# Six windowed-attention layers, run twice around a linear-attention block

A Trainium2 kernel in raw Bass, and a series of changes to it. Each change is traced through the code, then its result is given.

The kernel runs six transformer layers twice over 2048 tokens, with a linear-attention block between the two passes. Attention goes through a software pipeline in `step`: sixteen chunks of 128 tokens and four stages, so that step i projects chunk i, turns and scores chunk i-1, applies softmax to chunk i-2 and weighs values and projects out for chunk i-3. PE runs all matmuls and transposes into PSUM, ACT copies out of PSUM and takes exponentials, the vector engine does norms, softmax arithmetic and residuals, Pool rotates queries and keys, and SP issues the weight and `V2` loads. Each engine has its own program, and only counting semaphores order them; `c(k)` is the count that belongs to chunk i+k-1, running on across layers.

## The inputs

The reference program's inputs, by name, type and shape:

~~~text
L0_attn_x: float32 [1, 2048, 128]
L0_attn_norm1_g: float32 [128]
L0_attn_norm1_b: float32 [128]
L0_attn_qkv_w: float32 [384, 128]
L0_attn_proj_w: float32 [128, 128]
L0_attn_proj_b: float32 [128]
L0_attn_norm2_g: float32 [128]
L0_attn_norm2_b: float32 [128]
L0_attn_fc1_w: float32 [512, 128]
L0_attn_fc1_b: float32 [512]
L0_attn_fc2_w: float32 [128, 512]
L0_attn_fc2_b: float32 [128]
L0_ffn_Wqkv: float32 [6, 128, 3072]
L0_ffn_q_scale: float32 [6, 64]
L0_ffn_k_scale: float32 [6, 64]
L0_ffn_Wo: float32 [6, 1024, 128]
L0_ffn_ln_g: float32 [6, 128]
L0_ffn_ln_b: float32 [6, 128]
L0_ffn_W1: float32 [6, 128, 682]
L0_ffn_b1: float32 [6, 682]
L0_ffn_W2: float32 [6, 341, 128]
L0_ffn_b2: float32 [6, 128]
~~~

## The kernel

This version passes the check below. Parts that the changes do not touch are left out, as marked.

~~~python
from contextlib import ExitStack
import numpy as np
import concourse.bass as bass
from concourse import mybir
F32 = mybir.dt.float32
F32R = mybir.dt.float32r
BF16 = mybir.dt.bfloat16
I32 = mybir.dt.int32
ALU = mybir.AluOpType
ACT = mybir.ActivationFunctionType
AX = mybir.AxisListType
P = 128
NTOK = 2048
CH = 16
GT = 512
NG = NTOK // GT
DEPTH = 6
HEADS = 16
DH = 64
NP_ = HEADS // 2
WIN = 32
NW = P // WIN
DI = 341
FT = [(0, 114), (114, 114), (228, 113)]
MH = 8
EPS = 1e-5
QK_SCALE = 8.0
MASKED = -1.0e30
RSQRT_MAGIC = float(0x5F3759DF)
RSQRT_UNIT = 1.5
RAW, TQ, TK, SB, OB = 0, 2, 3, 4, 6
CEN, VAR, RB, YB = 0, 1, 1, 7
HB = (4, 5, 2, 3)
S_G, S_B, S_B2, S_B1A, S_B1G, NSMALL = 0, 1, 2, 3, 6, 9
M_G1, M_B1, M_PB, M_G2, M_B2, M_FC2B, M_FC1B, NMSMALL = 0, 1, 2, 3, 4, 5, 6, 10
def shape_constants():
# ... lines 37 to 44 left out
    rot = np.concatenate(
        [RSQRT_UNIT * np.concatenate([cos, cos, -sin, sin], 1) * np.tile(s, 4) for s in (scale, 1.0 / scale)], 1)
    rot = rot.astype(np.float32).reshape(CH, P, 4 * DH).transpose(1, 0, 2)
    to_next = np.tile(base ** (P / (WIN // 2)), 4).astype(np.float32).reshape(P, 1)
# ... lines 49 to 62 left out
def build(nc, a, out):
    ctx = ExitStack()
    with ctx:
        def sb(name, shape, dt=F32):
            return ctx.enter_context(nc.sbuf_tensor(name, shape, dt))
        def sem(name):
            return ctx.enter_context(nc.semaphore(name))
        XR = sb("XR", [P, NTOK])
        XA = sb("XA", [P, NTOK + 1])
        XB = sb("XB", [P, NTOK + 1])
        ROT = sb("ROT", [P, CH, 4 * DH])
        NEXT = sb("NEXT", [P, 1])
        MASKF = sb("MASKF", [P, 2, 2 * WIN])
        MASK = sb("MASK", [P, 2, 2 * WIN], BF16)
        EYE = sb("EYE", [P, P])
        EYEB = sb("EYEB", [P, P], BF16)
        CENTER = sb("CENTER", [P, P])
        BLOCKS = sb("BLOCKS", [P, P])
        SPREAD = sb("SPREAD", [P, P])
        MEAN = sb("MEAN", [P, 1])
        WH = sb("WH", [P, 3 * HEADS * DH], F32R)
        WL = sb("WL", [P, 3 * HEADS * DH], F32R)
        WO = sb("WO", [P, NP_, P])
        QKS = sb("QKS", [P, 4 * DH])
        W1 = sb("W1", [P, 2 * DI])
        W2 = sb("W2", [P, 3, P])
        SMALL = sb("SMALL", [P, NSMALL])
        XH = sb("XH", [P, 2, P], F32R)
        XL = sb("XL", [P, 2, P], F32R)
        RAWQK = sb("RAWQK", [P, 2, HEADS, DH])
        SQ = sb("SQ", [P, 2, HEADS, DH])
        SS = sb("SS", [P, 2 * HEADS])
        NX = sb("NX", [P, 2 * HEADS])
        NU = sb("NU", [P, 2 * HEADS])
        RN = sb("RN", [P, 2, HEADS])
        TAB = sb("TAB", [P, 4 * DH])
        QN = sb("QN", [P, 2, HEADS, DH])
        U = sb("U", [P, 2, HEADS, DH])
        V = sb("V", [P, 2, HEADS, DH])
        QT = sb("QT", [P, 2, NP_, P])
        KT = sb("KT", [P, 2, NP_, WIN + P])
        MX = sb("MX", [P, HEADS])
        SM = sb("SM", [P, HEADS, 2 * WIN])
        SUM = sb("SUM", [P, HEADS])
        PR = sb("PR", [P, HEADS, 2 * WIN])
        PT = sb("PT", [P, NP_, P])
        VS = sb("VS", [P, 2, HEADS * DH])
        V2 = sb("V2", [P, 2, NW, NP_ * DH])
        OT = sb("OT", [P, NP_, P])
        XF = sb("XF", [P, GT])
        D2 = RAWQK[:, 0, 0:8, :].rearrange("p a b -> p (a b)")
        DG = RAWQK[:, 0, 8:16, :].rearrange("p a b -> p (a b)")
        DIAG = RAWQK[:, 1, 0:8, :].rearrange("p a b -> p (a b)")
        V4 = sb("V4", [P, 4])
        NX4 = sb("NX4", [P, 4])
        NU4 = sb("NU4", [P, 4])
        R4 = sb("R4", [P, 4])
        XN = sb("XN", [P, NG, GT])
        gb_ = QT[:, :, :, :].rearrange("p a b c -> p (a b c)")
        ht_ = KT[:, :, :, :].rearrange("p a b c -> p (a b c)")
        GB = gb_[:, 0:3 * GT].rearrange("p (i t) -> p i t", t=GT)
        HT = ht_[:, 0:4 * GT].rearrange("p (i t) -> p i t", t=GT)
        W_IN = [U[:, 0], U[:, 1], V[:, 0]]
        W_IN = [w.rearrange("p a b -> p (a b)") for w in W_IN]
# ... lines 127 to 129 left out
        DIAGM = v_flat[:, 2 * GT:4 * GT].rearrange("p (g t) -> p g t", t=GT)
        HTM = (HT, DG4)
        XIO = QN[:, :, :, :].rearrange("p a b c -> p (a b c)").rearrange("p (c d) -> p c d", d=P)
        WQM = sb("WQM", [P, P])
        WKVM = sb("WKVM", [P, 2 * P])
        PROJ = sb("PROJ", [P, P])
        FC1 = sb("FC1", [P, 4 * P])
        FC2 = sb("FC2", [P, 4, P])
        MSMALL = sb("MSMALL", [P, NMSMALL])
        QB = QT[:, :, :, :].rearrange("p a b c -> p (a b c)")
        EL = SQ[:, :, :, :].rearrange("p a b c -> p (a b c)").rearrange("p (g t) -> p g t", t=GT)
        K4 = SM[:, :, :].rearrange("p a b -> p (a b)")[:, 0:GT].rearrange("p (j d) -> p j d", d=P)
        VX = sb("VX", [P, 4, P + 1])
        KVM = PR[:, 0:2, :].rearrange("p a b -> p (a b)")
        KSM = PR[:, 2:4, :].rearrange("p a b -> p (a b)")
        KS1 = sb("KS1", [P, 1])
        PS = ctx.enter_context(nc.psum_tensor("PS", [P, 8, 512], F32))
        consts = sem("consts"); init = sem("init"); cast = sem("cast")
        attn_w = sem("attn_w"); ffn_w = sem("ffn_w"); mid_w = sem("mid_w")
        w_in = sem("w_in"); w_high = sem("w_high"); w_split = sem("w_split"); xs_high = sem("xs_high"); xs_ready = sem("xs_ready"); tab_ready = sem("tab_ready")
        raw_q = sem("raw_q"); raw_k = sem("raw_k"); raw_v = sem("raw_v")
        sq_q = sem("sq_q"); sq_k = sem("sq_k"); v_evac = sem("v_evac")
        cp_q = sem("cp_q"); cp_k = sem("cp_k"); ptev0 = sem("ptev0"); raw_v0 = sem("raw_v0"); v0_evac = sem("v0_evac")
        qn_ready = sem("qn_ready"); u_q = sem("u_q"); u_k = sem("u_k"); rot_q = sem("rot_q"); vv_ready = sem("vv_ready"); rot_ready = sem("rot_ready")
        t0_ready = sem("t0_ready"); t1_ready = sem("t1_ready")
        tevq = sem("tevq"); tevq1 = sem("tevq1"); tev0 = sem("tev0"); tev1 = sem("tev1"); halo_ready = sem("halo_ready")
        s_ready = sem("s_ready"); sm_ready = sem("sm_ready"); e_ready = sem("e_ready")
        pn_ready = sem("pn_ready")
        pt_ready = sem("pt_ready"); ptev = sem("ptev")
        v2_even = sem("v2_even"); v2_odd = sem("v2_odd")
        o_ready = sem("o_ready"); otev = sem("otev"); wo_ready = sem("wo_ready"); xb_ready = sem("xb_ready")
        xa_ready = sem("xa_ready")
        xf_ready = sem("xf_ready"); cen_ready = sem("cen_ready"); d2_ready = sem("d2_ready")
        dg_ready = sem("dg_ready"); var_ready = sem("var_ready"); r4_ready = sem("r4_ready")
# ... lines 164 to 173 left out
        my_ready = sem("my_ready"); xr_mid = sem("xr_mid"); xr_half = sem("xr_half")
        o_t = sem("o_t"); o_c = sem("o_c"); stored = sem("stored")
        def val(eng, x):
            return x if isinstance(x, int) else eng.snap(x)
        def lncount(inv):
            return 1 + 4 * DEPTH * inv
        A_DMAS, W_DMAS, F_DMAS, V2_DMAS = 3, 2, 4, 16
        V2_INC = 16 * V2_DMAS
        def split(ap):
            return ap.rearrange("p (r j) d -> p r j d", r=2)
        def paired(ap):
            return ap.rearrange("p (j r) d -> p r j d", r=2)
        def per_dim(ap, n):
            return ap.unsqueeze(1).unsqueeze(1).broadcast_to([P, 2, NP_, n])
        def rep(ap, shape, axis):
            return ap.unsqueeze(axis).broadcast_to(shape)
        def stages(i):
            if not isinstance(i, int):
                return True, True, True, True
            return i < CH, 1 <= i <= CH, 2 <= i <= CH + 1, 3 <= i <= CH + 2
        def past(i, n):
            return not isinstance(i, int) or i >= n
# ... lines 196 to 200 left out
                def count(k):
                    if k not in kept:
                        kept[k] = val(eng, start + k)
                    return kept[k]
# ... lines 205 to 208 left out
                    def v2_at(pairs):
                        return val(eng, lay * (CH // 2 * V2_INC) + (inv * DEPTH * CH // 2 + pairs) * V2_INC)
# ... lines 211 to 247 left out
        def _(pe):
# ... lines 249 to 256 left out
            def ln_center(v, rhs, ready, value):
                pe.wait_ge(ready, value)
                pe.wait_ge(dg_ready, v)
                pe.matmul(PS[:, CEN, :], CENTER[:, :], rhs, start=True, stop=True).then_inc(cen_ready, 1)
            def ln_var(v):
                pe.wait_ge(d2_ready, v + 1)
                pe.wait_ge(ln_done, v)
                for j in range(4):
                    mm = pe.matmul(PS[:, VAR, j:j + 1], D2[:, j * P:(j + 1) * P], MEAN[:, :], start=True, stop=True)
                mm.then_inc(var_ready, 1)
            def ln_spread(v):
                pe.wait_ge(diag_ready, v + 1)
                pe.matmul(PS[:, RB, :], SPREAD[:, :], DIAG, start=True, stop=True).then_inc(rb_ready, 1)
            def norm_all(b, rhs, ready, values):
                def variance(g):
# ... lines 272 to 275 left out
                    for j in range(4):
                        mm = pe.matmul(PS[:, VAR, 4 * g + j:4 * g + j + 1], D2M[:, n % 2, j * P:(j + 1) * P],
                                       MEAN[:, :], start=True, stop=True)
                    mm.then_inc(m_var, 1)
                for g in range(NG):
                    n = 4 * b + g
# ... lines 282 to 294 left out
            def attn_start(inv, lay):
                pe.wait_ge(w_split, val(pe, lay * 3 + (inv * DEPTH + 1) * 3))
                pe.wait_ge(attn_w, val(pe, lay * (16 * A_DMAS) + (inv * DEPTH + 1) * 16 * A_DMAS))
            def project(part, p, b):
                w = slice((2 * part + b) * 512, (2 * part + b + 1) * 512)
                o = PS[:, RAW + b, :]
                pe.matmul(o, XH[:, p, :], WH[:, w], start=True, stop=False)
                pe.matmul(o, XL[:, p, :], WH[:, w], start=False, stop=False)
                return pe.matmul(o, XH[:, p, :], WL[:, w], start=False, stop=True)
            def turn(src, pairs):
                for n, (bank, pair) in enumerate(pairs):
                    at = (n % 4) * P
                    mm = pe.matmul(PS[:, bank, at:at + P], src(pair), EYE[:, :], is_transpose=True, start=True,
                                   stop=True, skip_group_check=True)
                return mm
            both = [(TQ + h // 4, h) for h in range(NP_)]
            def turn_qk(g, parts=range(2)):
                for qk in parts:
                    mm = turn(lambda h: V[:, qk, 2 * h:2 * h + 2, :].rearrange("p r d -> p (r d)"),
                              [(TQ + qk, 4 * g + j) for j in range(4)])
                return mm
            def score(q, heads):
                for j in heads:
                    for w in range(NW):
                        for r in range(2):
                            mm = pe.matmul(PS[WIN * w:WIN * (w + 1), SB + r, j * 2 * WIN:(j + 1) * 2 * WIN],
                                           QT[DH * r:DH * (r + 1), q, j, WIN * w:WIN * (w + 1)],
                                           KT[DH * r:DH * (r + 1), q, j, WIN * w:WIN * (w + 2)],
                                           start=False, stop=True, skip_group_check=True)
                return mm
            def weigh(p, pairs):
                for j in pairs:
                    for w in range(NW):
                        for r in range(2):
                            at = (j % 4) * P + WIN * w
                            mm = pe.matmul(PS[DH * r:DH * (r + 1), OB + j // 4, at:at + WIN],
                                           V2[DH * r:DH * (r + 1), p, w, j * DH:(j + 1) * DH],
                                           PT[DH * r:DH * (r + 1), j, WIN * w:WIN * (w + 1)],
                                           start=True, stop=True, skip_group_check=True)
                return mm
            def step(p, i, c, v2, within=None, part=None):
                if part is not None:
                    pe.wait_ge((xs_ready, cp_q, cp_k)[part], c(1))
                    mm = project(part, p, 0)
                    if part == 2:
                        mm.then_inc(raw_v0, 1)
                    project(part, p, 1).then_inc((raw_q, raw_k, raw_v)[part], 1)
                    return
# ... lines 343 to 357 left out
                if d:
                    weigh(q, range(6, 8)).then_inc(o_ready, 1)
                if within and not cc:
                    within()
                if cc:
                    score(p, range(4, 6))
                if a:
                    pe.wait_ge(cp_q, c(1))
                    project(1, p, 0)
                if a:
                    project(1, p, 1).then_inc(raw_k, 1)
                if cc:
                    score(p, range(6, 8)).then_inc(s_ready, 1)
                if d:
                    pe.wait_ge(otev, c(-2))
                    for h in range(NP_):
                        mm = pe.matmul(PS[:, OB, 0:P], WO[:, h, :], OT[:, h, :], start=(h == 0), stop=(h == NP_ - 1))
                    mm.then_inc(wo_ready, 1)
                if within and cc:
                    within()
# ... lines 378 to 382 left out
                if a:
                    pe.wait_ge(cp_k, c(1))
                    project(2, p, 0).then_inc(raw_v0, 1)
                if b:
                    pe.wait_ge(halo_ready, c(0))
                    if past(i, 2):
                        pe.wait_ge(sm_ready, c(-1))
                    for r in range(2):
                        pe.matmul(PS[:, SB + r, :], EYEB[:, :],
                                  rep(MASK[:, 1 if isinstance(i, int) and i == 1 else 0, :], [P, NP_, 2 * WIN], 1),
                                  start=True, stop=False, skip_group_check=True)
                    pe.wait_ge(tevq, c(0))
                    turn_qk(1, [0])
                    pe.wait_ge(tev0, c(0))
                    turn_qk(1, [1]).then_inc(t1_ready, 1)
                    score(q, range(0, 2))
                if cc:
                    pe.wait_ge(pn_ready, c(-1))
                    pe.wait_ge(v2_odd if p else v2_even, v2(-2))
                    if b:
                        pe.wait_ge(tevq1, c(0))
                    turn(lambda j: PR[:, 2 * j:2 * j + 2, :].rearrange("p r k -> p (r k)"), both[:4])
                    if b:
                        pe.wait_ge(tev1, c(0))
                    turn(lambda j: PR[:, 2 * j:2 * j + 2, :].rearrange("p r k -> p (r k)"), both[4:]).then_inc(pt_ready, 1)
                if b:
                    score(q, range(2, 4))
# ... lines 410 to 419 left out
            def norm_before(inv, lay, g):
                L = val(pe, lay * 4 + lncount(inv))
                if g == 0:
                    pe.wait_ge(v_evac, val(pe, lay * CH + (inv * DEPTH + 1) * CH))
                else:
                    ln_spread(val(pe, L + (g - 1)))
                if g < 3:
                    pe.wait_ge(ptev, val(pe, lay * CH + (inv * DEPTH * CH + CH + g - 2)))
                ln_center(val(pe, L + g), XF[:, :], xf_ready, val(pe, lay * 4 + (inv * DEPTH * 4 + g + 1)))
            def hidden(inv, lay, g, tiles):
                G3 = lay * 12 + inv * DEPTH * 12
                for t in tiles:
                    gate, n = t < 3, t % 3
                    if g == 0 and t < 4:
                        if t == 2:
                            pe.wait_ge(xb_ready, val(pe, lay * CH + (inv * DEPTH + 1) * CH))
                    elif t in (1, 2):
                        pe.wait_ge(ht_ready, val(pe, G3 + (3 * g - 3 + t)))
                    elif t == 0:
                        pe.wait_ge(gelu_ready, val(pe, G3 + 3 * g))
                    elif t == 3:
                        pe.wait_ge(ht_ready, val(pe, G3 + 3 * g))
                    else:
                        pe.wait_ge(gelu_ready, val(pe, G3 + (3 * g + t - 3)))
                    at, rows = FT[n]
                    at += DI if gate else 0
                    pe.matmul(PS[0:rows, HB[(6 * g + t) % 4], :], W1[:, at:at + rows], XN[:, g, :],
                              start=True, stop=True).then_inc(h_ready, 1)
            def norm_within(inv, lay, g):
                ln_var(val(pe, lay * 4 + (lncount(inv) + g)))
                if g == 2:
                    pe.wait_ge(ffn_w, val(pe, lay * (16 * F_DMAS) + (inv * DEPTH + 1) * 16 * F_DMAS))
                    pe.wait_ge(sm_ready, val(pe, lay * CH + (inv * DEPTH + 1) * CH))
                    pe.wait_ge(ln_done, val(pe, lay * 4 + (lncount(inv) + 1)))
                    hidden(inv, lay, 0, range(0, 2))
            def ffn(inv, lay, start_next):
                L = val(pe, lay * 4 + (lncount(inv) + 0))
                G = val(pe, lay * 4 + inv * DEPTH * 4)
                G3 = val(pe, lay * 12 + inv * DEPTH * 12)
                hidden(inv, lay, 0, range(2, 3))
                norm_before(inv, lay, NG - 1)
                hidden(inv, lay, 0, range(3, 6))
                ln_var(val(pe, L + (NG - 1)))
                for g in range(NG):
                    if g + 1 < NG:
                        pe.wait_ge(ln_done, val(pe, L + (g + 2)))
                        hidden(inv, lay, g + 1, range(0, 3))
                    if g > 0:
                        if g == 1:
                            pe.wait_ge(ln_done, val(pe, L + NG))
                        start_next(g - 1)
                    pe.wait_ge(ht_ready, val(pe, G3 + (3 * g + 3)))
                    if g > 0:
                        pe.wait_ge(xa_ready, val(pe, G + (g + 4 + 4 * inv)))
                    for n, (_, rows) in enumerate(FT):
                        mm = pe.matmul(PS[:, YB, :], W2[0:rows, n, :], HT[0:rows, n, :], start=(n == 0), stop=(n == 2))
                    mm.then_inc(y_ready, 1)
                    if g + 1 < NG:
                        hidden(inv, lay, g + 1, range(3, 6))
                    if g == 0:
                        ln_spread(val(pe, L + (NG - 1)))
            stack = layers(pe, step, attn_start, ffn, norm_before, norm_within)
            def group(x, g, at=0):
                return x[:, at + g * GT:at + (g + 1) * GT]
            norm_all(0, lambda g: group(XR, g), xr_ready, [NG] * NG)
# ... lines 485 to 488 left out
            def sum_kv(g):
                pe.wait_ge(k4_ready, g + 1)
                pe.wait_ge(vx_ready, g + 1)
                for j in range(4):
                    mm = pe.matmul(PS[:, 7, 0:P + 1], K4[:, j, :], VX[:, j, :], start=(g == 0 and j == 0),
                                   stop=(g == NG - 1 and j == 3))
                mm.then_inc(kv_ready, 1)
            pe.wait_ge(m_dg, 12)
            for g in range(NG):
# ... lines 498 to 510 left out
            def project_out(g):
                pe.wait_ge(ao_ready, g + 1)
                if g >= 2:
                    pe.wait_ge(x1_ready, g - 1)
                pe.matmul(PS[:, 2 * (g % 2), :], PROJ[:, :], EL[:, g % 2, :], start=True, stop=True).then_inc(proj_ready, 1)
# ... lines 516 to 550 left out
        def _(act):
            def ln(v, scale):
                act.wait_ge(cen_ready, val(act, v + 1))
                act.activation(D2, PS[:, CEN, :], ACT.Square).then_inc(d2_ready, 1)
                act.wait_ge(ln_done, v)
                act.activation(DG, PS[:, CEN, :], ACT.Copy, scale=scale).then_inc(dg_ready, 1)
# ... lines 557 to 559 left out
            for b in range(4):
                act.wait_ge(xt_ready, b + 1)
                act.activation(XR[:, b * GT:(b + 1) * GT], PS[:, b, :], ACT.Copy).then_inc(xr_ready, 1)
            def attn_start(inv, lay):
                act.wait_ge(init, 5)
                act.wait_ge(xa_ready, val(act, lay * 4 + (inv * DEPTH * 4 + 1 + 4 * inv)))
                act.wait_ge(ln_done, val(act, lay * 4 + lncount(inv)))
            def step(p, i, c, v2, within=None, part=None):
                a, b, cc, d = stages(i)
                q = 1 - p
                src = PS[:, RAW:RAW + 2, :]
                def shift(at, buf):
                    act.activation(XH[0:DH, buf, :], XA[0:DH, bass.ds(at + 1, P)], ACT.Copy)
                    act.activation(XH[DH:P, buf, :], XA[DH:P, bass.ds(at, P)], ACT.Copy).then_inc(xs_high, 1)
                def raw(k, ready, copied, done):
                    act.wait_ge(ready, c(1))
                    act.activation(RAWQK[:, k].rearrange("p (b h) d -> p b (h d)", b=2), src, ACT.Copy).then_inc(copied, 1)
                    act.wait_ge(copied, c(1))
                    act.activation(SQ[:, k], RAWQK[:, k], ACT.Square).then_inc(done, 1)
                def evac(g, ready, done, done_q=None):
                    act.wait_ge(ready, c(0))
                    ins = act.activation(QT[:, q, 4 * g:4 * g + 4, :], PS[:, TQ, :].rearrange("p (j t) -> p j t", t=P), ACT.Copy)
                    if done_q is not None:
                        ins.then_inc(done_q, 1)
                    act.activation(KT[:, q, 4 * g:4 * g + 4, WIN:], PS[:, TK, :].rearrange("p (j t) -> p j t", t=P),
                                   ACT.Copy).then_inc(done, 1)
                def keep_values(half):
                    act.wait_ge((raw_v0, raw_v)[half], c(1))
                    act.activation(VS[:, p, half * 512:(half + 1) * 512], PS[:, RAW + half, :],
                                   ACT.Copy).then_inc((v0_evac, v_evac)[half], 1)
# ... lines 590 to 600 left out
                    return
                if a:
                    if past(i, 1):
                        act.wait_ge(qn_ready, c(0))
                    raw(0, raw_q, cp_q, sq_q)
                if d:
                    act.wait_ge(o_ready, c(0))
                    act.activation(OT[:, :, :].rearrange("p (b j) t -> p b (j t)", b=2), PS[:, OB:OB + 2, :],
                                   ACT.Copy).then_inc(otev, 1)
                if a:
                    raw(1, raw_k, cp_k, sq_k)
                if b:
                    evac(0, t0_ready, tev0, tevq)
                if cc:
                    act.wait_ge(sm_ready, c(-1))
                    if past(i, 3):
                        act.wait_ge(pt_ready, c(-2))
                    act.activation(paired(PR[:, :, :]), split(SM[:, :, :]), ACT.Exp,
                                   scale=QK_SCALE).then_inc(e_ready, 1)
                if b:
                    evac(1, t1_ready, tev1, tevq1)
                    if past(i, 2):
                        act.wait_ge(s_ready, c(-1))
                    act.wait_ge(tev1, c(0))
                    act.activation(KT[:, p, :, 0:WIN], KT[:, q, :, P:P + WIN], ACT.Copy,
                                   scale=NEXT[:, :]).then_inc(halo_ready, 1)
                if cc:
                    act.wait_ge(pt_ready, c(-1))
                    act.activation(PT[:, 0:4, :].rearrange("p j t -> p (j t)"), PS[:, TQ, :], ACT.Copy).then_inc(ptev0, 1)
                    act.activation(PT[:, 4:8, :].rearrange("p j t -> p (j t)"), PS[:, TK, :], ACT.Copy).then_inc(ptev, 1)
                if a and not (isinstance(i, int) and i == CH - 1):
                    if past(i, 1):
# ... lines 633 to 641 left out
            def norm_before(inv, lay, g):
                L = val(act, lay * 4 + lncount(inv))
                if g == 0:
                    act.wait_ge(ffn_w, val(act, lay * (16 * F_DMAS) + (inv * DEPTH + 1) * 16 * F_DMAS))
                    act.wait_ge(qn_ready, val(act, lay * CH + (inv * DEPTH + 1) * CH))
                else:
                    act.wait_ge(cen_ready, val(act, L + g))
                act.wait_ge(xb_ready, val(act, lay * CH + (inv * DEPTH * CH + 4 * g + 4)))
                at = g * GT
                act.activation(XF[0:DH, :], XB[0:DH, at + 1:at + 1 + GT], ACT.Copy)
                act.activation(XF[DH:P, :], XB[DH:P, at:at + GT], ACT.Copy).then_inc(xf_ready, 1)
                ln(val(act, L + g), SMALL[:, S_G:S_G + 1])
            def norm_within(inv, lay, g):
                pass
            def ffn(inv, lay, start_next):
                G3 = val(act, lay * 12 + inv * DEPTH * 12)
                H6 = val(act, lay * 24 + inv * DEPTH * 24)
                norm_before(inv, lay, NG - 1)
                for g in range(NG):
                    if g == 2:
                        start_next(0)
                    for n, (_, rows) in enumerate(FT):
                        act.wait_ge(h_ready, val(act, H6 + (6 * g + n + 1)))
                        if g > 0:
                            act.wait_ge(ht_ready, val(act, G3 + (3 * g - 2 + n)))
                        act.activation(GB[0:rows, n, :], PS[0:rows, HB[(6 * g + n) % 4], :], ACT.Gelu,
                                       bias=SMALL[0:rows, S_B1G + n:S_B1G + n + 1]).then_inc(gelu_ready, 1)
                    if g > 1:
                        start_next(g - 1)
                start_next(3)
# ... lines 672 to 715 left out
        def _(dve):
# ... lines 717 to 747 left out
            def value(v, k):
                return val(dve, v + k)
# ... lines 750 to 755 left out
            def ln_diag(v):
                dve.wait_ge(rb_ready, v)
                for j in range(4):
                    ins = dve.tensor_scalar(DIAG[:, j * P:(j + 1) * P], EYE[:, :], R4[:, j:j + 1], None, ALU.mult)
                ins.then_inc(diag_ready, 1)
            def ln_apply(v, o, bias):
                dve.wait_ge(rb_ready, value(v, 1))
                dve.wait_ge(dg_ready, value(v, 1))
                dve.tensor_tensor(o, DG, PS[:, RB, :], ALU.mult)
                dve.drain()
                dve.tensor_scalar(o, o, bias, None, ALU.add).then_inc(ln_done, 1)
            def attn_start(inv, lay):
                pass
            def normalise(i, c):
                dve.drain()
                rsqrt(RN[:, :, :].rearrange("p a b -> p (a b)"), SS[:, :], NX[:, :], NU[:, :], 1e-24, ALU.max)
                dve.drain()
                if past(i, 1):
                    dve.wait_ge(vv_ready, c(0))
                for k in range(2):
                    ins = dve.tensor_tensor(QN[:, k], RAWQK[:, k], rep(RN[:, k, :], [P, HEADS, DH], 2), ALU.mult)
                ins.then_inc(qn_ready, 1)
            def rotate(k, n):
                if k == 0:
                    dve.wait_ge(tab_ready, n)
                dve.tensor_tensor(paired(U[:, k]), split(QN[:, k]), per_dim(TAB[:, 2 * k * DH:(2 * k + 1) * DH], DH),
                                  ALU.mult).then_inc((u_q, u_k)[k], 1)
            def step(p, i, c, v2, within=None, part=None):
                a, b, cc, d = stages(i)
                def rest(k, at, buf):
                    dve.wait_ge(xs_high, c(k))
                    dve.tensor_tensor(XL[0:DH, buf, :], XA[0:DH, bass.ds(at + 1, P)], XH[0:DH, buf, :].bitcast(F32),
                                      ALU.subtract)
                    dve.tensor_tensor(XL[DH:P, buf, :], XA[DH:P, bass.ds(at, P)], XH[DH:P, buf, :].bitcast(F32),
                                      ALU.subtract).then_inc(xs_ready, 1)
                def sum_squares(k):
                    dve.wait_ge((sq_q, sq_k)[k], c(1))
                    dve.tensor_reduce(SS[:, k * HEADS:(k + 1) * HEADS], SQ[:, k], AX.X, ALU.add)
# ... lines 794 to 800 left out
                        rest(2, P, 1)
                        normalise(i, c)
                    else:
                        dve.drain()
                        rotate(0, c(1))
                    return
                if b:
                    rotate(1, None)
                if within and not cc:
                    within()
                if a:
                    sum_squares(0)
                if cc:
                    dve.wait_ge(s_ready, c(-1))
                    sc = PS[:, SB:SB + 2, :].rearrange("p b (j k) -> p (b j) k", k=2 * WIN)
                    dve.tensor_reduce(MX[:, :], sc, AX.X, ALU.max)
                    dve.drain()
                    dve.tensor_tensor(SM[:, :, :], sc, rep(MX[:, :], [P, HEADS, 2 * WIN], 2),
                                      ALU.subtract).then_inc(sm_ready, 1)
                if a:
                    sum_squares(1)
                if d:
                    dve.wait_ge(wo_ready, c(-2))
                    at = (i - 3) * P + 1
                    dve.tensor_tensor(XB[:, bass.ds(at, P)], PS[:, OB, 0:P], XA[:, bass.ds(at, P)],
                                      ALU.add).then_inc(xb_ready, 1)
                if within and cc:
                    within()
                if a:
                    normalise(i, c)
                if cc:
                    dve.wait_ge(e_ready, c(-1))
                    dve.tensor_reduce(SUM[:, :], PR[:, :, :], AX.X, ALU.add)
                if a or cc:
                    dve.drain()
                if cc:
                    dve.reciprocal(SUM[:, :], SUM[:, :])
                    dve.drain()
                    dve.tensor_tensor(PR[:, :, :], PR[:, :, :], rep(SUM[:, :], [P, HEADS, 2 * WIN], 2),
                                      ALU.mult).then_inc(pn_ready, 1)
                if a and not (isinstance(i, int) and i == CH - 1):
                    rest(2, i * P + P, 1 - p)
                if a:
                    if past(i, 1):
                        dve.wait_ge(rot_ready, c(0))
                    rotate(0, c(1))
            def norm_before(inv, lay, g):
                if g == 0:
                    dve.wait_ge(ffn_w, val(dve, lay * (16 * F_DMAS) + (inv * DEPTH + 1) * 16 * F_DMAS))
                else:
                    ln_apply(val(dve, lay * 4 + (lncount(inv) + g - 1)), XN[:, g - 1, :], SMALL[:, S_B:S_B + 1])
            def norm_within(inv, lay, g):
                v = val(dve, lay * 4 + (lncount(inv) + g))
                ln_rstd(v)
                ln_diag(v)
            def ffn(inv, lay, start_next):
                G = val(dve, lay * 4 + inv * DEPTH * 4)
                G3 = val(dve, lay * 12 + inv * DEPTH * 12)
                H6 = val(dve, lay * 24 + inv * DEPTH * 24)
                norm_before(inv, lay, NG - 1)
                for g in range(NG):
                    for n, (_, rows) in enumerate(FT):
                        dve.wait_ge(h_ready, val(dve, H6 + (6 * g + n + 4)))
                        dve.wait_ge(gelu_ready, val(dve, G3 + (3 * g + n + 1)))
                        if g > 0:
                            dve.wait_ge(y_ready, val(dve, G + g))
                        dve.scalar_tensor_tensor(HT[0:rows, n, :], PS[0:rows, HB[(6 * g + n + 3) % 4], :],
                                                 SMALL[0:rows, S_B1A + n:S_B1A + n + 1], GB[0:rows, n, :],
                                                 ALU.add, ALU.mult).then_inc(ht_ready, 1)
                    if g == 0:
                        norm_within(inv, lay, NG - 1)
                    if g > 0:
                        start_next(g - 1)
                    dve.wait_ge(y_ready, val(dve, G + (g + 1)))
                    s = slice(1 + g * GT, 1 + (g + 1) * GT)
                    dve.scalar_tensor_tensor(XA[:, s], PS[:, YB, :], SMALL[:, S_B2:S_B2 + 1], XB[:, s],
                                             ALU.add, ALU.add).then_inc(xa_ready, 1)
                    if g == 0:
                        norm_before(inv, lay, NG)
                start_next(3)
            stack = layers(dve, step, attn_start, ffn, norm_before, norm_within, parts=4)
            def norm_all(b, o, bias=None, done=None):
                dve.wait_ge(m_var, 4 * b + 4)
                dve.tensor_copy(SS[:, 0:16], PS[:, VAR, 0:16])
                dve.drain()
                r = RN[:, 0, :]
                rsqrt(r, SS[:, 0:16], NX[:, 0:16], NU[:, 0:16], EPS, ALU.add).then_inc(m_r, 1)
                dve.drain()
                def apply(g):
# ... lines 890 to 910 left out
            def group(x, g, at=0):
                return x[:, at + g * GT:at + (g + 1) * GT]
            def add_half():
                for g in range(NG):
                    r = XR[:, g * GT:(g + 1) * GT]
                    dve.scalar_tensor_tensor(r, XA[:, 1 + g * GT:1 + (g + 1) * GT], 0.5, r,
                                             ALU.mult, ALU.add).then_inc(xr_half, 1)
# ... lines 918 to 946 left out
            def add_projected(g):
                dve.wait_ge(proj_ready, g + 1)
                dve.scalar_tensor_tensor(group(XB, g, 1), PS[:, 2 * (g % 2), :], MSMALL[:, M_PB:M_PB + 1],
                                         group(XB, g, 1), ALU.add, ALU.add).then_inc(x1_ready, 1)
# ... lines 951 to 974 left out
        def _(pool):
            pool.wait_ge(consts, 16 * 6)
            def split_weights(number, base):
                pool.wait_ge(w_in, number)
                for k in range(3):
# ... lines 980 to 982 left out
                    pool.wait_ge(w_high, base(k + 1))
                    pool.tensor_tensor(WL[:, w], W_IN[k], WH[:, w].bitcast(F32), ALU.subtract).then_inc(w_split, 1)
            pool.wait_ge(init, 5)
            split_weights(16 * W_DMAS, lambda k: k)
            def attn_start(inv, lay):
                pool.wait_ge(attn_w, pool.snap(lay * (16 * A_DMAS) + (inv * DEPTH + 1) * 16 * A_DMAS))
            def step(p, i, c, v2, within=None, part=None):
                if not stages(i)[0]:
                    return
                if past(i, 1):
                    pool.wait_ge(rot_ready, c(0))
                rot = ROT[:, bass.ds(i, 1), :].rearrange("p a b -> p (a b)")
                pool.tensor_tensor(TAB[:, :], rot, QKS[:, :], ALU.mult).then_inc(tab_ready, 1)
                pool.wait_ge(tab_ready, c(1))
                pool.wait_ge(qn_ready, c(1))
                if past(i, 1):
                    pool.wait_ge(t1_ready, c(0))
                half = DH // 2
                for k in range(2):
                    for h in range(2):
                        t = TAB[:, (2 * k + 1) * DH + h * half:(2 * k + 1) * DH + (h + 1) * half]
                        ins = pool.tensor_tensor(paired(V[:, k])[:, :, :, h * half:(h + 1) * half],
                                                 split(QN[:, k])[:, :, :, (1 - h) * half:(2 - h) * half],
                                                 per_dim(t, half), ALU.mult)
                ins.then_inc(vv_ready, 1)
                pool.wait_ge(u_q, c(1))
                pool.wait_ge(vv_ready, c(1))
                pool.tensor_tensor(V[:, 0], V[:, 0], U[:, 0], ALU.add).then_inc(rot_q, 1)
                pool.wait_ge(u_k, c(1))
                pool.tensor_tensor(V[:, 1], V[:, 1], U[:, 1], ALU.add).then_inc(rot_ready, 1)
            def ffn(inv, lay, start_next):
                split_weights(pool.snap(lay * (16 * W_DMAS) + (inv * DEPTH + 2) * 16 * W_DMAS),
                              lambda k: pool.snap(lay * 3 + ((inv * DEPTH + 1) * 3 + k)))
# ... lines 1016 to 1019 left out
        def _(sp):
# ... lines 1021 to 1025 left out
            def load_projections(lay):
                n = HEADS * DH
                sp.dma_start(U[:, :, :, :].rearrange("p a b c -> p (a b c)"),
                             a["wqkv"][bass.ds(lay, 1), :, 0:2 * n].rearrange("l p n -> p (l n)")).then_inc(w_in, 16)
                sp.dma_start(W_IN[2], a["wqkv"][bass.ds(lay, 1), :, 2 * n:3 * n].rearrange("l p n -> p (l n)")).then_inc(w_in, 16)
            def load_attn(lay):
                for r in range(2):
                    sp.dma_start(WO[DH * r:DH * (r + 1), :, :],
                                 a["wo"][bass.ds(lay, 1), r * NP_ * DH:(r + 1) * NP_ * DH].rearrange(
                                     "l (j d) n -> d (l j) n", d=DH)).then_inc(attn_w, 16)
                sp.dma_start(QKS[:, :], a["qks"][bass.ds(lay, 1), :].broadcast_to([P, 4 * DH])).then_inc(attn_w, 16)
            def load_ffn(lay):
                sp.dma_start(W1[:, :], a["w1"][bass.ds(lay, 1)].rearrange("l p n -> p (l n)")).then_inc(ffn_w, 16)
                sp.dma_start(W2[0:FT[0][1], 0:2, :],
                             a["w2"][bass.ds(lay, 1), 0:FT[2][0]].rearrange("l (i p) n -> p (l i) n", i=2)).then_inc(ffn_w, 16)
                sp.dma_start(W2[0:FT[2][1], 2, :],
                             a["w2"][bass.ds(lay, 1), FT[2][0]:DI].rearrange("l p n -> p (l n)")).then_inc(ffn_w, 16)
                sp.dma_start(SMALL[:, :], a["small"][bass.ds(lay, 1)].rearrange("l p n -> p (l n)")).then_inc(ffn_w, 16)
            load_projections(0)
            load_attn(0)
# ... lines 1046 to 1055 left out
            def step(p, i, c, v2, within=None, part=None):
                if not stages(i)[0]:
                    return
                done = v2_odd if p else v2_even
                sp.wait_ge(v_evac, c(1))
                sp.wait_ge(o_ready, c(1))
                for r in range(2):
                    cols = slice(r * 512, (r + 1) * 512)
                    for w in range(NW):
                        own = VS[WIN * w:WIN * (w + 1), p, cols]
                        before = VS[WIN * (w - 1):WIN * w, p, cols] if w else VS[P - WIN:P, 1 - p, cols]
                        sp.dma_start(V2[DH * r:DH * r + WIN, p, w, :], before).then_inc(done, 16)
                        sp.dma_start(V2[DH * r + WIN:DH * (r + 1), p, w, :], own).then_inc(done, 16)
            def ffn(inv, lay, start_next):
                sp.wait_ge(init, 5)
                sp.wait_ge(t1_ready, sp.snap(lay * CH + (inv * DEPTH + 1) * CH))
                load_projections(lay + 1)
                sp.wait_ge(init, 5)
                sp.wait_ge(xb_ready, sp.snap(lay * CH + (inv * DEPTH + 1) * CH))
                load_attn(lay + 1)
            sp.wait_ge(init, 5)
# ... lines 1077 to 1079 left out
            stack(1)
            sp.wait_ge(attn_w, 16 * A_DMAS * (2 * DEPTH + 1))
            sp.wait_ge(w_in, 16 * W_DMAS * (2 * DEPTH + 1))
            for b in range(4):
                sp.wait_ge(o_c, b + 1)
# ... lines 1085 to 1087 left out
def kernel(**inputs):
    import concourse.bacc as bacc
    from concourse.bass_utils import run_bass_kernel_spmd
    def get(name):
        return np.ascontiguousarray(inputs[name])
    def again(w):
        return np.concatenate([w, w[:1]], 0)
    def swapped(w):
        return np.concatenate([w[:, DH // 2:], w[:, :DH // 2]], 1)
    def tiles(v):
        cols = np.zeros((v.shape[0], P, 3), v.dtype)
        for n, (at, rows) in enumerate(FT):
            cols[:, :rows, n] = v[:, at:at + rows]
        return cols
# ... lines 1102 to 1119 left out
    aps = {n: nc.dram_tensor(n, v.shape, mybir.dt.from_np(v.dtype), kind="ExternalInput").ap() for n, v in arrays.items()}
    out = nc.dram_tensor("out", (1, NTOK, P), F32, kind="ExternalOutput").ap()
# ... lines 1122 to 1125 left out
~~~

## The check

Each version is built for the chip and then run in the instruction-level simulator with its race detector on. The run must end, and the outputs must be finite and agree with the reference within bounds. A version can fail by a data race (a PSUM bank conflict among them), a semaphore race, a deadlock, NaN or inf, wrong values, a read of memory that it has not written, or a refusal by the build. The simulator fills memory that was never written with NaN and refuses most reads of bytes that still belong to an earlier tile.

## Change 1, to the kernel above

This one passes the check and is taken as given; some later changes start from it.

~~~diff
--- before.py
+++ after.py
@@ -108,6 +108,7 @@
         PT = sb("PT", [P, NP_, P])
         VS = sb("VS", [P, 2, HEADS * DH])
         V2 = sb("V2", [P, 2, NW, NP_ * DH])
+        ON = sb("ON", [P, HEADS, DH])
         OT = sb("OT", [P, NP_, P])
         XF = sb("XF", [P, GT])
         D2 = RAWQK[:, 0, 0:8, :].rearrange("p a b -> p (a b)")
@@ -154,7 +155,7 @@
         t0_ready = sem("t0_ready"); t1_ready = sem("t1_ready")
         tevq = sem("tevq"); tevq1 = sem("tevq1"); tev0 = sem("tev0"); tev1 = sem("tev1"); halo_ready = sem("halo_ready")
         s_ready = sem("s_ready"); sm_ready = sem("sm_ready"); e_ready = sem("e_ready")
-        pn_ready = sem("pn_ready")
+        rs_ready = sem("rs_ready"); on_ready = sem("on_ready"); to_ready = sem("to_ready")
         pt_ready = sem("pt_ready"); ptev = sem("ptev")
         v2_even = sem("v2_even"); v2_odd = sem("v2_odd")
         o_ready = sem("o_ready"); otev = sem("otev"); wo_ready = sem("wo_ready"); xb_ready = sem("xb_ready")
@@ -177,7 +178,7 @@
             return x if isinstance(x, int) else eng.snap(x)
         def lncount(inv):
             return 1 + 4 * DEPTH * inv
-        A_DMAS, W_DMAS, F_DMAS, V2_DMAS = 3, 2, 4, 16
+        A_DMAS, W_DMAS, F_DMAS, V2_DMAS = 2, 2, 4, 16
         V2_INC = 16 * V2_DMAS
         def split(ap):
             return ap.rearrange("p (r j) d -> p r j d", r=2)
@@ -326,10 +327,9 @@
                 for j in pairs:
                     for w in range(NW):
                         for r in range(2):
-                            at = (j % 4) * P + WIN * w
-                            mm = pe.matmul(PS[DH * r:DH * (r + 1), OB + j // 4, at:at + WIN],
+                            mm = pe.matmul(PS[WIN * w:WIN * (w + 1), OB + r, j * DH:(j + 1) * DH],
+                                           PT[DH * r:DH * (r + 1), j, WIN * w:WIN * (w + 1)],
                                            V2[DH * r:DH * (r + 1), p, w, j * DH:(j + 1) * DH],
-                                           PT[DH * r:DH * (r + 1), j, WIN * w:WIN * (w + 1)],
                                            start=True, stop=True, skip_group_check=True)
                 return mm
             def step(p, i, c, v2, within=None, part=None):
@@ -364,6 +364,9 @@
                 if a:
                     pe.wait_ge(cp_q, c(1))
                     project(1, p, 0)
+                if d:
+                    pe.wait_ge(on_ready, c(-2))
+                    turn(lambda h: ON[:, 2 * h:2 * h + 2, :].rearrange("p r d -> p (r d)"), both).then_inc(to_ready, 1)
                 if a:
                     project(1, p, 1).then_inc(raw_k, 1)
                 if cc:
@@ -397,7 +400,7 @@
                     turn_qk(1, [1]).then_inc(t1_ready, 1)
                     score(q, range(0, 2))
                 if cc:
-                    pe.wait_ge(pn_ready, c(-1))
+                    pe.wait_ge(e_ready, c(-1))
                     pe.wait_ge(v2_odd if p else v2_even, v2(-2))
                     if b:
                         pe.wait_ge(tevq1, c(0))
@@ -604,8 +607,8 @@
                         act.wait_ge(qn_ready, c(0))
                     raw(0, raw_q, cp_q, sq_q)
                 if d:
-                    act.wait_ge(o_ready, c(0))
-                    act.activation(OT[:, :, :].rearrange("p (b j) t -> p b (j t)", b=2), PS[:, OB:OB + 2, :],
+                    act.wait_ge(to_ready, c(-2))
+                    act.activation(OT[:, :, :].rearrange("p (b j) t -> p b (j t)", b=2), PS[:, TQ:TQ + 2, :],
                                    ACT.Copy).then_inc(otev, 1)
                 if a:
                     raw(1, raw_k, cp_k, sq_k)
@@ -804,6 +807,11 @@
                         dve.drain()
                         rotate(0, c(1))
                     return
+                if d:
+                    dve.wait_ge(o_ready, c(0))
+                    rsum = SUM[:, :].rearrange("p (j r) -> p r j", r=2).unsqueeze(3).broadcast_to([P, 2, NP_, DH])
+                    dve.tensor_tensor(split(ON[:, :, :]), PS[:, OB:OB + 2, :].rearrange("p r (j d) -> p r j d", d=DH),
+                                      rsum, ALU.mult).then_inc(on_ready, 1)
                 if b:
                     rotate(1, None)
                 if within and not cc:
@@ -828,22 +836,21 @@
                     within()
                 if a:
                     normalise(i, c)
+                if a and not (isinstance(i, int) and i == CH - 1):
+                    rest(2, i * P + P, 1 - p)
                 if cc:
                     dve.wait_ge(e_ready, c(-1))
                     dve.tensor_reduce(SUM[:, :], PR[:, :, :], AX.X, ALU.add)
                 if a or cc:
                     dve.drain()
                 if cc:
-                    dve.reciprocal(SUM[:, :], SUM[:, :])
-                    dve.drain()
-                    dve.tensor_tensor(PR[:, :, :], PR[:, :, :], rep(SUM[:, :], [P, HEADS, 2 * WIN], 2),
-                                      ALU.mult).then_inc(pn_ready, 1)
-                if a and not (isinstance(i, int) and i == CH - 1):
-                    rest(2, i * P + P, 1 - p)
+                    dve.reciprocal(SUM[:, :], SUM[:, :]).then_inc(rs_ready, 1)
                 if a:
                     if past(i, 1):
                         dve.wait_ge(rot_ready, c(0))
                     rotate(0, c(1))
+                if cc:
+                    dve.drain()
             def norm_before(inv, lay, g):
                 if g == 0:
                     dve.wait_ge(ffn_w, val(dve, lay * (16 * F_DMAS) + (inv * DEPTH + 1) * 16 * F_DMAS))
@@ -1029,10 +1036,7 @@
                              a["wqkv"][bass.ds(lay, 1), :, 0:2 * n].rearrange("l p n -> p (l n)")).then_inc(w_in, 16)
                 sp.dma_start(W_IN[2], a["wqkv"][bass.ds(lay, 1), :, 2 * n:3 * n].rearrange("l p n -> p (l n)")).then_inc(w_in, 16)
             def load_attn(lay):
-                for r in range(2):
-                    sp.dma_start(WO[DH * r:DH * (r + 1), :, :],
-                                 a["wo"][bass.ds(lay, 1), r * NP_ * DH:(r + 1) * NP_ * DH].rearrange(
-                                     "l (j d) n -> d (l j) n", d=DH)).then_inc(attn_w, 16)
+                sp.dma_start(WO[:, :, :], a["wo"][bass.ds(lay, 1)].rearrange("l (h p) n -> p (l h) n", p=P)).then_inc(attn_w, 16)
                 sp.dma_start(QKS[:, :], a["qks"][bass.ds(lay, 1), :].broadcast_to([P, 4 * DH])).then_inc(attn_w, 16)
             def load_ffn(lay):
                 sp.dma_start(W1[:, :], a["w1"][bass.ds(lay, 1)].rearrange("l p n -> p (l n)")).then_inc(ffn_w, 16)
~~~

## Change 2, on top of change 1

~~~diff
--- before.py
+++ after.py
@@ -102,7 +102,8 @@
         QT = sb("QT", [P, 2, NP_, P])
         KT = sb("KT", [P, 2, NP_, WIN + P])
         MX = sb("MX", [P, HEADS])
-        SM = sb("SM", [P, HEADS, 2 * WIN])
+        NB = sb("NB", [P, HEADS])
+        K4S = sb("K4S", [P, GT])
         SUM = sb("SUM", [P, HEADS])
         PR = sb("PR", [P, HEADS, 2 * WIN])
         PT = sb("PT", [P, NP_, P])
@@ -139,7 +140,7 @@
         MSMALL = sb("MSMALL", [P, NMSMALL])
         QB = QT[:, :, :, :].rearrange("p a b c -> p (a b c)")
         EL = SQ[:, :, :, :].rearrange("p a b c -> p (a b c)").rearrange("p (g t) -> p g t", t=GT)
-        K4 = SM[:, :, :].rearrange("p a b -> p (a b)")[:, 0:GT].rearrange("p (j d) -> p j d", d=P)
+        K4 = K4S[:, :].rearrange("p (j d) -> p j d", d=P)
         VX = sb("VX", [P, 4, P + 1])
         KVM = PR[:, 0:2, :].rearrange("p a b -> p (a b)")
         KSM = PR[:, 2:4, :].rearrange("p a b -> p (a b)")
@@ -154,7 +155,7 @@
         qn_ready = sem("qn_ready"); u_q = sem("u_q"); u_k = sem("u_k"); rot_q = sem("rot_q"); vv_ready = sem("vv_ready"); rot_ready = sem("rot_ready")
         t0_ready = sem("t0_ready"); t1_ready = sem("t1_ready")
         tevq = sem("tevq"); tevq1 = sem("tevq1"); tev0 = sem("tev0"); tev1 = sem("tev1"); halo_ready = sem("halo_ready")
-        s_ready = sem("s_ready"); sm_ready = sem("sm_ready"); e_ready = sem("e_ready")
+        s_ready = sem("s_ready"); nb_ready = sem("nb_ready"); e_ready = sem("e_ready")
         rs_ready = sem("rs_ready"); on_ready = sem("on_ready"); to_ready = sem("to_ready")
         pt_ready = sem("pt_ready"); ptev = sem("ptev")
         v2_even = sem("v2_even"); v2_odd = sem("v2_odd")
@@ -389,7 +390,7 @@
                 if b:
                     pe.wait_ge(halo_ready, c(0))
                     if past(i, 2):
-                        pe.wait_ge(sm_ready, c(-1))
+                        pe.wait_ge(e_ready, c(-1))
                     for r in range(2):
                         pe.matmul(PS[:, SB + r, :], EYEB[:, :],
                                   rep(MASK[:, 1 if isinstance(i, int) and i == 1 else 0, :], [P, NP_, 2 * WIN], 1),
@@ -452,7 +453,7 @@
                 ln_var(val(pe, lay * 4 + (lncount(inv) + g)))
                 if g == 2:
                     pe.wait_ge(ffn_w, val(pe, lay * (16 * F_DMAS) + (inv * DEPTH + 1) * 16 * F_DMAS))
-                    pe.wait_ge(sm_ready, val(pe, lay * CH + (inv * DEPTH + 1) * CH))
+                    pe.wait_ge(e_ready, val(pe, lay * CH + (inv * DEPTH + 1) * CH))
                     pe.wait_ge(ln_done, val(pe, lay * 4 + (lncount(inv) + 1)))
                     hidden(inv, lay, 0, range(0, 2))
             def ffn(inv, lay, start_next):
@@ -615,11 +616,16 @@
                 if b:
                     evac(0, t0_ready, tev0, tevq)
                 if cc:
-                    act.wait_ge(sm_ready, c(-1))
+                    act.wait_ge(nb_ready, c(-1))
                     if past(i, 3):
                         act.wait_ge(pt_ready, c(-2))
-                    act.activation(paired(PR[:, :, :]), split(SM[:, :, :]), ACT.Exp,
-                                   scale=QK_SCALE).then_inc(e_ready, 1)
+                        act.wait_ge(rs_ready, c(-2))
+                    for h in range(HEADS):
+                        r, j = h % 2, h // 2
+                        ins = act.activation(PR[:, h, :], PS[:, SB + r, j * 2 * WIN:(j + 1) * 2 * WIN], ACT.Exp,
+                                             bias=NB[:, r * NP_ + j:r * NP_ + j + 1], scale=QK_SCALE,
+                                             accum_out=SUM[:, h:h + 1])
+                    ins.then_inc(e_ready, 1)
                 if b:
                     evac(1, t1_ready, tev1, tevq1)
                     if past(i, 2):
@@ -823,8 +829,7 @@
                     sc = PS[:, SB:SB + 2, :].rearrange("p b (j k) -> p (b j) k", k=2 * WIN)
                     dve.tensor_reduce(MX[:, :], sc, AX.X, ALU.max)
                     dve.drain()
-                    dve.tensor_tensor(SM[:, :, :], sc, rep(MX[:, :], [P, HEADS, 2 * WIN], 2),
-                                      ALU.subtract).then_inc(sm_ready, 1)
+                    dve.tensor_scalar(NB[:, :], MX[:, :], -QK_SCALE, None, ALU.mult).then_inc(nb_ready, 1)
                 if a:
                     sum_squares(1)
                 if d:
@@ -838,12 +843,10 @@
                     normalise(i, c)
                 if a and not (isinstance(i, int) and i == CH - 1):
                     rest(2, i * P + P, 1 - p)
-                if cc:
-                    dve.wait_ge(e_ready, c(-1))
-                    dve.tensor_reduce(SUM[:, :], PR[:, :, :], AX.X, ALU.add)
                 if a or cc:
                     dve.drain()
                 if cc:
+                    dve.wait_ge(e_ready, c(-1))
                     dve.reciprocal(SUM[:, :], SUM[:, :]).then_inc(rs_ready, 1)
                 if a:
                     if past(i, 1):
~~~

The change has the scalar engine compute the exponentials straight from the score banks, with `NB` as bias and row sums accumulated into `SUM`, and removes `SM`. Two things are to be checked: whether `e_ready` orders every read of the `SB` banks before their next write, and whether each `SUM` slot stays unwritten until its reciprocal has been taken and multiplied into `ON`.

Two engines read the `SB` banks in step i: the vector engine's max reduction, and sixteen `Exp` activations on ACT. The reduction precedes `nb_ready`, which ACT awaits at `c(-1)`, and `e_ready` is attached to the sixteenth activation. On the PSUM page the Trainium skill states that the ScalarE queue is strict FIFO, so that one count covers every read. The next chunk's mask matmuls wait for `e_ready` at `c(-1)`. The first FFN matmuls into banks 4 and 5 wait for all 16 counts of the layer. `Exp` needs `s_ready` from earlier in PE's step and nothing from the masks, so no circle forms.

`Exp` for head h = 2j+r fills `SUM[:, h:h+1]`, the slot that `rsum` later pairs with bank `OB + r`, column block j. The reciprocal follows `e_ready`, and the drain that ends the step separates it from the next step's `ON` multiply. ACT's next overwrite of `SUM` waits for `nb_ready`, which the vector engine raises below that multiply in the same step. The slot is consumed before it is rewritten.

Verdict: it passes the check.

Result: the version passed the check.

## Change 3, to the kernel above

~~~diff
--- before.py
+++ after.py
@@ -177,7 +177,7 @@
             return x if isinstance(x, int) else eng.snap(x)
         def lncount(inv):
             return 1 + 4 * DEPTH * inv
-        A_DMAS, W_DMAS, F_DMAS, V2_DMAS = 3, 2, 4, 16
+        A_DMAS, W_DMAS, F_DMAS, V2_DMAS = 2, 2, 4, 16
         V2_INC = 16 * V2_DMAS
         def split(ap):
             return ap.rearrange("p (r j) d -> p r j d", r=2)
@@ -828,6 +828,8 @@
                     within()
                 if a:
                     normalise(i, c)
+                if a and not (isinstance(i, int) and i == CH - 1):
+                    rest(2, i * P + P, 1 - p)
                 if cc:
                     dve.wait_ge(e_ready, c(-1))
                     dve.tensor_reduce(SUM[:, :], PR[:, :, :], AX.X, ALU.add)
@@ -838,8 +840,6 @@
                     dve.drain()
                     dve.tensor_tensor(PR[:, :, :], PR[:, :, :], rep(SUM[:, :], [P, HEADS, 2 * WIN], 2),
                                       ALU.mult).then_inc(pn_ready, 1)
-                if a and not (isinstance(i, int) and i == CH - 1):
-                    rest(2, i * P + P, 1 - p)
                 if a:
                     if past(i, 1):
                         dve.wait_ge(rot_ready, c(0))
~~~

The change sets `A_DMAS` to 2 and moves the vector engine's `rest(2, i * P + P, 1 - p)` from after the `PR` multiply to just after `normalise`. Two things are to be checked: whether the `attn_w` thresholds cover every DMA that `load_attn` issues, and whether `xs_high` can reach `c(2)` without a `pn_ready` that the vector engine raises only after the moved call.

`load_attn` issues three DMAs: two halves of `WO` in `for r in range(2):` and one for `QKS`, each with `.then_inc(attn_w, 16)`, so a layer adds 48. With `A_DMAS` at 2, Pool's `attn_start` in the first layer waits for 1 × 16 × 2 = 32. The Trainium skill, on its DMA page, says that completion is not FIFO per issuing engine. The first and second DMA can supply the 32, and so can the second and third. If `QKS` is the one missing, `pool.tensor_tensor(TAB[:, :], rot, QKS[:, :], ALU.mult)` reads it unloaded. The wait no longer names a definite set of loads, which is a semaphore race.

A second fault sits at the moved `rest`. It awaits `xs_high` at `c(2)`; ACT's block with `rest`'s condition lies below `act.wait_ge(pt_ready, c(-1))`; PE raises `pt_ready` after `pn_ready`; and the vector engine raises `pn_ready` below the moved call. That circle needs `cc`, hence step 2, whose `normalise` first awaits Pool's `vv_ready`. Pool is past its ambiguous wait by then, so the `attn_w` fault is met first.

Verdict: it fails with a semaphore race.

Result: the version failed with a semaphore race.

~~~text
SemaphoreRace: Pool (I-12848) waits for semaphore $103 attn_w >= 32, which can be met by SP (I-13233) (incremented it to 16), SP (I-13234) (incremented it to 32) and also by SP (I-13234) (incremented it to 32), SP (I-13235) (incremented it to 48): on hardware the wait may pass after either.
~~~

## Change 4, on top of change 1

~~~diff
--- before.py
+++ after.py
@@ -618,6 +618,7 @@
                     act.wait_ge(sm_ready, c(-1))
                     if past(i, 3):
                         act.wait_ge(pt_ready, c(-2))
+                        act.wait_ge(rs_ready, c(-2))
                     act.activation(paired(PR[:, :, :]), split(SM[:, :, :]), ACT.Exp,
                                    scale=QK_SCALE).then_inc(e_ready, 1)
                 if b:
~~~

The change makes the scalar engine wait for `rs_ready` at `c(-2)`, beside its `pt_ready` wait, before the `Exp` that writes `PR`. Two things are to be checked: whether the vector engine can raise `rs_ready` to `c(-2)` without needing the `e_ready` of that same `Exp`, and whether `rs_ready` rises once per `cc` step so that `c(-2)` names the previous chunk in every layer.

The vector engine raises `rs_ready` on the reciprocal in each `cc` step. In step i that reciprocal belongs to chunk i-2 and makes the count `c(-1)`; the new wait asks for `c(-2)`, which step i-1 supplies. That earlier reciprocal waited for the `e_ready` of step i-1's `Exp`, already behind ACT. The `rest` above it needs `xs_high` from ACT's step i-1, reached through a `pt_ready` for which PE awaits `e_ready`, the `V2` loads and the `tevq1` and `tev1` of ACT's step i-1. None of these needs step i's `Exp`. Besides, `act.wait_ge(sm_ready, c(-1))` stands just above, and the vector engine raises that count in step i, below the reciprocal of step i-1 in its own queue. The wait blocks nothing further.

`cc` is `2 <= i <= CH + 1`, sixteen steps, so `rs_ready` gains 16 per layer, the stride of `c`. The guard `past(i, 3)` skips step 2, which has no earlier reciprocal in its layer. In step 3 `c(-2)` is one above the layer's base, raised in step 2; in step 17 it is 15 above, raised in step 16. Counts and waits agree in every layer.

Verdict: it passes the check.

Result: the version passed the check.
